# A change to a kernel

A Trainium2 kernel in raw Bass. Each change is traced through the code before it is run; then its result is given, and at the end why.

## The inputs

From the reference program:

~~~python
kernel_name = 'mk_perceiver_d1_seqx_r2_b2b66c'
~~~

The reference program's inputs, by name, type and shape:

~~~text
x: float32 [1, 256, 512]
ctx_1024: float32 [1, 25088, 512]
L0_xattn_Wq: float32 [512, 512]
L0_xattn_Wk: float32 [512, 512]
L0_xattn_Wv: float32 [512, 512]
L0_xattn_Wo: float32 [512, 512]
L0_attn_Wqk: float32 [512, 1024]
L0_attn_bqk: float32 [1024]
L0_attn_Wv: float32 [512, 512]
L0_attn_bv: float32 [512]
L0_attn_Wn: float32 [512, 16]
L0_attn_bn: float32 [16]
L0_attn_Wo: float32 [512, 512]
L0_attn_bo: float32 [512]
L0_ffn_w1_w: float32 [2048, 512]
L0_ffn_w1_s: float32 [2048]
L0_ffn_w2_w: float32 [2048, 512]
L0_ffn_w2_s: float32 [2048]
L0_ffn_h1_w: float32 [2048, 2048]
L0_ffn_h1_s: float32 [2048]
L0_ffn_h2_w: float32 [2048, 2048]
L0_ffn_h2_s: float32 [2048]
L0_ffn_w3_w: float32 [512, 2048]
L0_ffn_w3_s: float32 [512]
~~~

## The kernel

This version passes the check below. Parts that the changes do not touch are left out, as marked.

~~~python
from contextlib import ExitStack
import numpy as np
import concourse.bass as bass
from concourse import mybir
F32 = mybir.dt.float32
F32R = mybir.dt.float32r
I32 = mybir.dt.int32
BF16 = mybir.dt.bfloat16
ALU = mybir.AluOpType
ACT = mybir.ActivationFunctionType
P = 128
L = 256
E = 512
S = 25088
H = 16
D = E // H
HID = 2048
KE = E // P
KH = HID // P
LT = L // P
HG = P // D
G = H // HG
CH = 512
NC = S // CH
TC = CH // P
HE = E // 2
HS = CH // 2
# ... lines 28 to 30 left out
def f32(ap):
    return ap.bitcast(F32)
class Chain:
    def __init__(self, engine, sem):
        self.engine, self.sem, self.n = engine, sem, 0
    def add(self, instruction):
# ... lines 37 to 41 left out
class Layernorm:
    def __init__(self, nc, dve, x, xn, stats, mv, chain, var_ready, sd_ready, done):
        self.nc, self.dve, self.x, self.xn, self.stats, self.mv = nc, dve, x, xn, stats, mv
        self.chain, self.var_ready, self.sd_ready, self.done = chain, var_ready, sd_ready, done
    def sums(self, a, at, part, source=None):
        source = self.x[:, a, at] if source is None else source
        self.chain.wait(self.chain.add(self.nc.vector.bn_stats(self.stats[:, part, :], source)))
    def variance(self, a, parts):
        self.nc.vector.bn_aggr(self.mv[:, a, 0:2], self.stats[:, parts, :]).then_inc(self.var_ready, 1)
    def moments(self, a):
        self.sums(a, slice(0, E), a)
        self.variance(a, a)
# ... lines 54 to 62 stand in the diff
    nc.scalar.activation(mv[:, a, 2:3], mv[:, a, 1:2], ACT.Sqrt, bias=keep["eps"][:]).then_inc(sd_ready, 1)
def table(nc, keep, function):
    one = keep["one"]
    keep["tables"] += 1
    nc.scalar.activation(one[:, keep["tables"]:keep["tables"] + 1], one[:, 0:1], function)
def keep_clock(nc, keep, to, n):
    zeros = keep["zeros"]
    for _ in range(n):
        nc.tensor.matmul(to, zeros[:, 0:P], zeros[:], start=True, stop=True, skip_group_check=True)
def apart(nc, to, rows, n, offset):
    for _ in range(n):
        nc.tensor.matmul(to[:, 0:L], rows[:, 0:P], rows[:, P + offset // 4:P + offset // 4 + L],
                         start=True, stop=True, skip_group_check=True)
def cross_attention(nc, x, ctxT, wqT, wkT, wvT, woT, wqk, wv, bv, wo, w_all, biases, keep):
    ident, x1, qst, next_weights = keep["ident"], keep["x1"], keep["rows"][0], keep["weights"][1]
    with ExitStack() as stack:
        def sb(name, shape, dt=F32):
            return stack.enter_context(nc.sbuf_tensor(name, shape, dt))
        sem, block = keep["sem"], keep["block"]
# ... lines 82 to 93 left out
        parts_r, parts = keep["two_types"](stack, "parts", [P, 4, 2, HS])
# ... lines 95 to 98 left out
        stats, mv = sb("ln_stats", [P, LT, 6]), sb("ln_mv", [P, LT, 4])
        zeros = keep["zeros"]
        piece, bias, bits = next_weights[:, 3, 2:4, :].bitcast(I32), tmp[:].rearrange("p k n -> p (k n)"), keep["bits"]
# ... lines 102 to 119 left out
        xn = probs[:, 5, :].rearrange("p (a n) -> p a n", a=LT)
        spare = kst_f32[:, 1, :, :, :, :].rearrange("p i j r n -> p (i j r n)")
        wk_sum = spare[:, 0:2048].rearrange("p (i k n) -> p i k n", i=4, k=2)
        xnT = spare[:, 2048:3072].rearrange("p (k l) -> p k l", k=KE)
# ... lines 124 to 128 left out
        sc = [stack.enter_context(nc.psum_tensor(f"sc{i}", [P, HG * L], F32)) for i in range(2)]
        kp = stack.enter_context(nc.psum_tensor("kp", [P, CH], F32))
        vp = stack.enter_context(nc.psum_tensor("vp", [P, E], F32))
        acc = stack.enter_context(nc.psum_tensor("acc", [P, G, L], F32))
# ... lines 133 to 137 left out
        ident_zero, const_ready, chain = sem("ident_zero"), sem("const_ready"), sem("dve_chain")
        var_ready, sd_ready, xn_ready = sem("var_ready"), sem("sd_ready"), sem("xn_ready")
        xnT_made, xnT_ready, q_made = sem("xnT_made"), sem("xnT_ready"), sem("q_made")
        one_ready, zeros_ready, rows_zero = sem("one_ready"), sem("zeros_ready"), sem("rows_zero")
        xn1_ready, xn1T_made, xn1T_ready = sem("xn1_ready"), sem("xn1T_made"), sem("xn1T_ready")
        bv_loaded, v1_made, v1_ready = sem("bv_loaded"), sem("v1_made"), sem("v1_ready")
# ... lines 144 to 146 left out
        x_step, x_hi, x_ready = sem("x_step"), sem("x_hi"), sem("x_ready")
# ... lines 148 to 152 left out
        k0_made, v0_made, v0_saved = sem("k0_made"), sem("v0_made"), sem("v0_saved")
        v_made, vt_saved, v11_saved, v_sum = sem("v_made"), sem("vt_saved"), sem("v11_saved"), sem("v_sum")
# ... lines 155 to 161 stand in the diff
        wo_hi, xn1T_hi = sem("wo_hi"), sem("xn1T_hi")
        x_rows = x[0].rearrange("(a p) n -> p a n", p=P)
        SCALE = float(D) ** -0.5
# ... lines 165 to 171 stand in the diff
        def w_part(w, w_of, lower_left, s, n):
            if n <= 4:
# ... lines 174 to 184 left out
        def v_at(par, q):
            i, j = QUADRANT[q]
            return v[:, par, 2 * j:2 * j + 2, HE * i:HE * (i + 1)]
        BY_HALF = [(t, g) for half, groups in enumerate(((0, 1, 2, 3), (2, 3, 0, 1))) for pair in (groups[:2], groups[2:])
                   for t in (2 * half, 2 * half + 1) for g in pair]
        GROUPS_DONE = (2, 3, 0, 1)
        N = TC * G
        PLACE = (4, 5, 2, 3, 6, 7, 8, 0, 1)
        def unit_of(par, n):
# ... lines 194 to 201 stand in the diff
            return before + 1 - N * (1 - par)
        SUMS = {3: ("t", 3), 4: ("t", 2), 5: ("t", 1), 6: (2, 2), 7: (3, 3)}
        K_PART = {"t": 0, 1: 0, 2: 2, 3: 1}
# ... lines 205 to 216 left out
        def _(sp):
            for j in range(2):
                sp.dma_start(quarter(wk_raw, 0, j), quarter(wkT, 0, j)).then_inc(wk_loaded[j], 16)
            sp.dma_start(wk_raw[:, :, HE:E], wkT[:, :, HE:E]).then_inc(wk_loaded[2], 16)
            sp.dma_start(wv_raw[:, :, 0:HE], wvT[:, :, 0:HE]).then_inc(wv_loaded[0], 16)
            sp.dma_start(x_sb, x_rows).then_inc(x_loaded, 16)
            sp.dma_start(wv_raw[:, :, HE:E], wvT[:, :, HE:E]).then_inc(wv_loaded[1], 16)
            sp.dma_start(raw[:, :, HS:CH], ctxT[0][:, :, HS:CH]).then_inc(ctx0_loaded[2], 16)
            sp.dma_start(wq_raw, wqT).then_inc(wq_loaded, 16)
            def stack_hi(m, q):
# ... lines 227 to 231 left out
                for j in range(HG):
                    sp.dma_start(f32(kst[0:D, half, i, j, :, :]), f32(kr_hi[D * j:D * (j + 1), q % 2, :, :])).then_inc(hi_moved[q], 16)
# ... lines 234 to 241 left out
            def stack_twice(m, q):
                i, half = QUADRANT[q]
                to = f32(kst[:, half, i, :, :, :])
# ... lines 245 to 252 left out
            def stack_queries():
                to = f32(qst[:, :, :, :])
# ... lines 255 to 298 left out
        def _(act):
# ... lines 300 to 394 left out
            def seed(to, a, summed):
                act.wait_ge(x_loaded, 32)
                act.wait_ge(summed, (NC - 1) * 5)
                nc.scalar.activation(to[:], x1[:, a, :], ACT.Copy).then_inc(x_seeded, 1)
# ... lines 399 to 450 left out
            table(nc, keep, ACT.Sqrt)
            for a in range(LT):
# ... lines 453 to 461 stand in the diff
        def _(dve):
            own = Chain(dve, chain)
            norm = Layernorm(nc, dve, x_sb, xn, stats, mv, own, var_ready, sd_ready, 0)
            def x_sums(n, i):
                b11, b12, b21, b22 = (quarter(raw, j, k) for k in range(2) for j in range(2))
                if i == 3:
                    nc.vector.tensor_tensor(b11, b12, b11, ALU.subtract).then_inc(x_step, 1)
                    dve.wait_ge(x_step, n * 4 + 1)
                    nc.vector.tensor_tensor(tmp[:], b22, b11, ALU.subtract).then_inc(x_step, 1)
                    dve.wait_ge(x_step, n * 4 + 2)
                elif i == 4:
                    nc.vector.tensor_tensor(b12, b22, b12, ALU.subtract).then_inc(x_step, 1)
                    dve.wait_ge(x_step, n * 4 + 3)
                elif i == 5:
                    nc.vector.tensor_tensor(tmp[:], b21, tmp[:], ALU.subtract).then_inc(x_step, 1)
                    dve.wait_ge(x_step, n * 4 + 4)
            def x_rest(n, i):
                dve.wait_ge(x_hi, n * 7 + i)
                nc.vector.tensor_tensor(xc[:, i - 1, :, 1, :], x_source(raw, i), f32(xc[:, i - 1, :, 0, :]),
                                        ALU.subtract).then_inc(x_ready, 1)
            def x_combo(m, i, first=False):
# ... lines 483 to 491 left out
                nc.vector.tensor_copy(xc[:, i - 1, :, 0, :], x_source(raw, i)).then_inc(x_hi, 1)
                x_rest(m - 1, i)
            def wk_rest(n):
                dve.wait_ge(wk_hi, n)
                source, to = w_part(wk_raw, wk, 0, wk_sum, n)
                nc.vector.tensor_tensor(to[:, :, 1, :], source, f32(to[:, :, 0, :]), ALU.subtract).then_inc(wk_ready, 1)
            def wv_rest(n):
                dve.wait_ge(wv_hi, n)
                source, to = w_part(wv_raw, wv_c, 1, wv_sum, n)
# ... lines 501 to 641 left out
            def later_round(to, source, n):
                nc.vector.tensor_copy(to, source).then_inc(later_hi, 1)
                dve.wait_ge(later_hi, n)
            def later_rest(parts_of, source, at, ready):
                hi, lo = parts_of
                nc.vector.tensor_tensor(lo[:, at], source[:, at], f32(hi[:, at]), ALU.subtract).then_inc(ready, 1)
# ... lines 648 to 658 left out
            later_rest(keep["wn_parts"], keep["wn"], slice(0, KE), wn_split)
            dve.wait_ge(piece_used, UNITS * TC + 1)
            for n, g in enumerate(GROUPS_DONE):
                dve.wait_ge(probs_used, NC * N - (0 if g < 2 else TC))
                nc.vector.tensor_copy(oT[0][:, g, :], acc[:, g, :]).then_inc(o_hi, 1)
                dve.wait_ge(o_hi, n + 1)
                nc.vector.tensor_tensor(oT[1][:, g, :], acc[:, g, :], f32(oT[0][:, g, :]),
                                        ALU.subtract).then_inc(o_saved, 1)
            dve.wait_ge(x_loaded, 32)
            norm = Layernorm(nc, dve, x1, keep["xn"], stats, mv, own, var_ready, sd_ready, LT)
            def projected(a, made):
# ... lines 670 to 694 stand in the diff
        @block.tensor
        def _(pe):
            pe.wait_ge(zeros_ready, 1)
            keep_clock(nc, keep, kp[:], 8)
            for b in range(G * L // 512):
                nc.tensor.matmul(acc[:, 2 * b:2 * b + 2, :], zeros[:, 0:P], zeros[:], start=True, stop=True,
                                 skip_group_check=True)
            pe.wait_ge(rows_zero, 1)
            apart(nc, vp, v_r[:, 0, 0, :], 4, 64)
            def transposed(a):
                pe.wait_ge(xn_ready, a + 1)
# ... lines 706 to 709 left out
            TERMS = ((0, 0), (1, 0), (0, 1))
# ... lines 711 to 855 left out
            def one(c, par, first, k_next, split_next, looped):
# ... lines 857 to 968 left out
                    odd()
                else:
# ... lines 971 to 1010 stand in the diff
    w_rounded, w_split = keep["w_rounded"], keep["w_split"]
    SW = L + P
    with ExitStack() as stack:
        def sb(name, shape, dt=F32):
            return stack.enter_context(nc.sbuf_tensor(name, shape, dt))
        sem, block = keep["sem"], keep["block"]
        TERMS = ((0, 0), (1, 0), (0, 1))
        wn_parts, bqk_sb, bn_sb, bo_sb = keep["wn_parts"], keep["bqk"], keep["bn"], sb("bo_sb", [P, E])
        bn_neg = sb("bn_neg", [H, 1])
        xnT = keep["xnT"]
        qT = sb("qT", [P, G, L])
        v = keep["v"]
        kT = keep["rows"][1][:, 3, :, :]
        xn = kT.rearrange("p g l -> p (g l)").rearrange("p (a n) -> p a n", a=LT)
        heads_r, n_parts = sb("heads_r", [H, G, P], F32R), [sb(f"n_part{b}", [H, L], F32R) for b in range(2)]
# ... lines 1026 to 1032 stand in the diff
        qk_p = [stack.enter_context(nc.psum_tensor(f"qk_p{i}", [P, 2, L], F32)) for i in range(2)]
        st_p = stack.enter_context(nc.psum_tensor("st_p", [P, HG, 512], F32))
        xT_psum = stack.enter_context(nc.psum_tensor("xT_psum", [P, LT, E], F32))
        cx_p = xT_psum[:, :, :].rearrange("p a n -> p (a n)").rearrange("p (g l) -> p g l", g=G)
        rows_p, n_p = cx_p, st_p[0:H, 0, 0:L]
        def norm_of(a):
            return xT_psum[:, a, :].rearrange("p (k l) -> p k l", k=KE)
        HALVES = (slice(0, HE), slice(HE, E))
        PARTS = ((0, slice(0, E)), (1, HALVES[0]), (1, HALVES[1]))
# ... lines 1042 to 1047 stand in the diff
        mask_one, heads_one, heads_step, const_ready = (
            sem("mask_one"), sem("heads_one"), sem("heads_step"), sem("const2_ready"))
        chain, var_ready, sd_ready, shift_ready = sem("chain2"), sem("var2"), sem("sd2"), sem("shift2_ready")
        xn_ready = [sem(f"xn2_ready{a}") for a in range(LT)]
# ... lines 1052 to 1054 left out
        st_made, st_ready, cx_made, cx_ready = sem("st_made"), sem("st_ready"), sem("cx_made"), sem("cx_ready")
        cx_hi, cx_split = sem("cx_hi"), sem("cx_split")
        low_bits_ready, differs_ready, inexact_ready = sem("low_bits_ready"), sem("differs_ready"), sem("inexact_ready")
        rows_zero = sem("rows2_zero")
        ones_ready, inexact_made = sem("ones_ready"), sem("inexact_made")
# ... lines 1060 to 1066 stand in the diff
            sp.dma_start(bo_sb[:], bo.partition_broadcast(P)).then_inc(bo_loaded, 16)
            for i, s in enumerate(scales):
                sp.dma_start(keep["scales"][:, i, :], s).then_inc(keep["scales_loaded"], 16)
            sp.dma_start(keep["s3"][:], s3.partition_broadcast(P)).then_inc(keep["scales_loaded"], 16)
            sp.wait_ge(keep["v1_made"], LT)
            sp.dma_start(raw[:, 0, :], w_all[0]).then_inc(raw_loaded[0], 16)
            sp.wait_ge(qk_made, G)
# ... lines 1074 to 1076 left out
        def _(pool):
            pool.wait_ge(keep["o_projected"], LT)
            nc.gpsimd.memset(ones[:], 1.0).then_inc(ones_ready, 1)
            nc.gpsimd.memset(f32(rows_of_zeros[:]), 0.0).then_inc(rows_zero, 1)
            nc.gpsimd.memset(heads[:], 1.0).then_inc(heads_one, 1)
            nc.gpsimd.memset(mask[:], 1.0).then_inc(mask_one, 1)
            pool.wait_ge(heads_one, 1)
            nc.gpsimd.affine_select(out=heads[:], in_=heads[:], compare_op=ALU.is_ge, fill=0.0, base=0,
                                    pattern=[[P, G], [1, P]], channel_multiplier=-D).then_inc(heads_step, 1)
            pool.wait_ge(heads_step, 1)
# ... lines 1087 to 1099 stand in the diff
                                     bias=bqk_sb[:, g:g + 1]).then_inc(q_ready, 1)
                if g == 0:
                    act.wait_ge(bn_ready, 1)
                    act.wait_ge(n_made, 1)
                    nc.scalar.activation(n_inv[:], n_p, ACT.Exp, bias=bn_neg[:], scale=-1.0).then_inc(n_ready, 1)
                    table(nc, keep, ACT.Sqrt)
# ... lines 1106 to 1111 stand in the diff
            def seed(n, read, count):
                a, at = PARTS[n]
                act.wait_ge(read, count)
                nc.scalar.activation(out_p[n], x1[:, a, at], ACT.Copy).then_inc(x_seeded, 1)
# ... lines 1116 to 1132 stand in the diff
                act.wait_ge(xT_made, n + 1)
                nc.scalar.activation(x_part(x_hi, n), xT_p[n], ACT.Copy).then_inc(x_rounded, 1)
            table(nc, keep, ACT.Silu)
        @block.vector
        def _(dve):
            dve.wait_ge(bias_loaded, 16 * 3)
            nc.vector.tensor_scalar_mul(bn_neg[:], bn_sb[:], -1.0).then_inc(bn_ready, 1)
            def keys(g):
                dve.wait_ge(q_ready, g + 1)
# ... lines 1142 to 1150 stand in the diff
            def context_rest(g):
                dve.wait_ge(cx_hi, g + 1)
                nc.vector.tensor_tensor(cT_parts[1][:, g, :], cT[:, g, :], f32(cT_parts[0][:, g, :]),
                                        ALU.subtract).then_inc(cx_split, 1)
# ... lines 1155 to 1160 left out
            dve.wait_ge(const_ready, 1)
# ... lines 1162 to 1164 left out
            nc.vector.tensor_copy(n_parts[0][:], n_inv[:]).then_inc(n_hi, 1)
            dve.wait_ge(n_hi, 1)
# ... lines 1167 to 1178 stand in the diff
            keys(3)
            masked(2)
# ... lines 1181 to 1186 left out
            dve.wait_ge(cx_made, G)
# ... lines 1188 to 1192 left out
            nc.vector.tensor_copy(keep["any_inexact"][:], st_p[0:1, 0, 0:1]).then_inc(keep["inexact_ready"], 1)
            own = Chain(dve, chain)
            norm = Layernorm(nc, dve, x2, xn, stats, mv, own, var_ready, sd_ready, 0)
            def summed(n):
                dve.wait_ge(out_made, n + 1)
                norm.sums(*PARTS[n], n, out_p[n])
            def residual(n):
                a, at = PARTS[n]
# ... lines 1201 to 1217 stand in the diff
                dve.wait_ge(x_rounded, n + 1)
                nc.vector.tensor_tensor(x_part(x_lo, n), xT_p[n], f32(x_part(x_hi, n)),
                                        ALU.subtract).then_inc(keep["x_split"], 1)
        @block.tensor
        def _(pe):
            pe.wait_ge(keep["wq_split"], 1)
            pe.wait_ge(keep["wk_split"], 1)
            def queries_keys(g):
# ... lines 1226 to 1228 left out
                for b, parts_of in enumerate((keep["wq"], keep["wk"])):
                    for w, x in TERMS:
                        for k in range(KE):
                            last = nc.tensor.matmul(qk_p[g % 2][:, b, :], parts_of[w][:, k, g * P:(g + 1) * P],
                                                    xnT[x][:, k, :], start=b + k + w + x == 0,
                                                    stop=x == 1 and k == KE - 1, skip_group_check=True)
                last.then_inc(qk_made, 1)
            def scores(g):
# ... lines 1237 to 1254 stand in the diff
                    for j in range(HG):
                        h = g * HG + j
# ... lines 1257 to 1263 stand in the diff
            for w, x in TERMS:
                for k in range(KE):
                    last = nc.tensor.matmul(n_p, wn_parts[w][:, k, :], xnT[x][:, k, :],
                                            start=k + w + x == 0, stop=x == 1 and k == KE - 1)
            last.then_inc(n_made, 1)
# ... lines 1269 to 1274 stand in the diff
            last.then_inc(rows_made, 1)
            scores(0)
            queries_keys(2)
            scores(1)
            queries_keys(3)
            scores(2)
            weigh(0)
            weigh(1)
            scores(3)
            weigh(2)
            pe.wait_ge(keep["wo_split"], 1)
            pe.wait_ge(q_ready, G)
            pe.wait_ge(k_ready, G)
            def project(n, groups):
                a, at = PARTS[n]
# ... lines 1290 to 1301 left out
            nc.tensor.matmul(st_p[0:1, 0, 0:1], inexact[:], ones[:], start=True, stop=True).then_inc(inexact_made, 1)
# ... lines 1303 to 1307 left out
            apart(nc, st_p[:, 1, :], rows_of_zeros, 8, 0)
            def transpose_norm(n):
                a, slices = (0, range(KE)) if n == 0 else (1, range(2 * n - 2, 2 * n))
                if n == 0:
                    pe.wait_ge(xn_ready[0], 1)
                else:
                    pe.wait_ge(xn_ready[1], n)
                for k in slices:
# ... lines 1316 to 1322 stand in the diff
UH = KH
U3 = KH // 4
RING = 4
AHEAD = 2
# ... lines 1327 to 1343 left out
def mlp(nc, w_all, out, keep):
    x2, raw, raw_loaded = keep["x2"], keep["raw"], keep["raw_loaded"]
    w_hi, w_lo, w_rounded, w_split = keep["w_hi"], keep["w_lo"], keep["w_rounded"], keep["w_split"]
    with ExitStack() as stack:
        def sb(name, shape, dt=F32):
            return stack.enter_context(nc.sbuf_tensor(name, shape, dt))
        sem, block = keep["sem"], keep["block"]
# ... lines 1351 to 1357 left out
        ps = [stack.enter_context(nc.psum_tensor(f"ps{i}", [P, 2, L], F32)) for i in range(4)]
        py = [stack.enter_context(nc.psum_tensor(f"py{i}", [P, E], F32)) for i in range(LT)]
        scales_loaded, stored = keep["scales_loaded"], sem("stored")
        sums_ready, act_ready, hf_ready = sem("sums_ready"), sem("act_ready"), sem("hf_ready")
# ... lines 1362 to 1406 left out
        def _(dve):
            dve.wait_ge(scales_loaded, 16 * 5)
            def hidden(exact):
                n = 1 if exact else UNIT
                for u in range(AHEAD):
                    dve.wait_ge(w_rounded, u + 1)
                    nc.vector.tensor_tensor(w_lo[:, u, 0:n], raw[:, u, 0:n], f32(w_hi[:, u, 0:n]),
                                            ALU.subtract).then_inc(w_split, 1)
                def w_rest(layer, i, q):
                    at = (q + AHEAD) % RING
                    dve.wait_ge(w_rounded, i * RING + (FIRST[layer] + q + AHEAD + 1))
                    nc.vector.tensor_tensor(w_lo[:, at, 0:n], raw[:, at, 0:n], f32(w_hi[:, at, 0:n]),
                                            ALU.subtract).then_inc(w_split, 1)
                def h_split(n, o, slot, to):
                    nc.vector.tensor_copy(h_hi[to][:, bass.ds(o, 1), :], hf[:, slot:slot + 1, :]).then_inc(h_rounded, 1)
                    dve.wait_ge(h_rounded, n + 1)
                    nc.vector.tensor_tensor(h_lo[to][:, bass.ds(o, 1), :], hf[:, slot:slot + 1, :],
                                            f32(h_hi[to][:, bass.ds(o, 1), :]), ALU.subtract).then_inc(h_ready, 1)
                def one(layer, i, q):
                    if not (layer == 4 and q + AHEAD >= U3):
                        w_rest(layer, i, q)
                    if layer == 1:
                        for n in (2 * (i * RING + q), 2 * (i * RING + q) + 1):
# ... lines 1430 to 1432 left out
                            nc.vector.scalar_tensor_tensor(out=hf[:, n % 2, :], in0=ps[n % 4][:, 1, :],
                                                           scalar=scale[:, 1, n:n + 1], in1=gate[:, n % 2, :],
                                                           op0=ALU.mult, op1=ALU.mult).then_inc(hf_ready, 1)
                            dve.wait_ge(hf_ready, n + 1)
                            h_split(n, n, n % 2, 0)
                    elif layer < 4:
                        n = i * RING + (TILE0[layer] + q)
# ... lines 1440 to 1445 stand in the diff
                    dve.wait_ge(y_step, a + 1)
                    nc.vector.tensor_tensor(y[:, a, :], y[:, a, :], x2[:, a, :], ALU.add).then_inc(y_ready, 1)
# ... lines 1448 to 1454 left out
        def _(pe):
            def multiply(exact):
# ... lines 1457 to 1463 stand in the diff
                        hi = w_hi[:, q, :].rearrange("p (w o k n) -> p w o k n", w=2, o=2, k=KE)
# ... lines 1465 to 1470 stand in the diff
                                m = 0
                                for wt, x in terms(hi, lo, keep["x_hi"], keep["x_lo"]):
                                    for k in (0, 2, 1, 3):
                                        last = nc.tensor.matmul(ps[n % 4][:, w, :], wt[:, w, o, k, :], x[:, k, :],
                                                                start=m == 0, stop=m == passes * KE - 1)
                                        m += 1
                            last.then_inc(sums_ready, 1)
                    elif layer < 4:
                        hi = w_hi[:, q, :].rearrange("p (k n) -> p k n", k=KH)
                        lo = w_lo[:, q, :].rearrange("p (k n) -> p k n", k=KH)
# ... lines 1481 to 1490 left out
                        last.then_inc(sums_ready, 1)
                    else:
                        hi = w_hi[:, q, :].rearrange("p (k n) -> p k n", k=4)
                        lo = w_lo[:, q, :].rearrange("p (k n) -> p k n", k=4)
                        pe.wait_ge(h_ready, 2 * KH + 4 * q + 4)
                        for a in range(LT):
                            rows = slice(a * P, (a + 1) * P)
# ... lines 1498 to 1513 left out
def build(nc, x, ctxT, wqT, wkT, wvT, woT, wqk, bqk, wv, bv, wn, bn, wo, bo,
          w_all, s1, s2, sh1, sh2, s3, out):
    with ExitStack() as stack:
        def sb(name, shape, dt=F32):
            return stack.enter_context(nc.sbuf_tensor(name, shape, dt))
        def sem(name):
            return stack.enter_context(nc.semaphore(name))
# ... lines 1521 to 1525 left out
        keep = {"ident": sb("ident", [P, P]), "x1": sb("x1", [P, LT, E]), "bits": sb("bits", [P, PIECE], I32),
                "zeros": sb("zeros", [P, 512], BF16), "one": sb("one", [P, 8]), "tables": 0, "eps": sb("eps", [P, 1]),
                "weights": two_types(stack, "weights", [P, 4, KE, E]), "rows": two_types(stack, "rows", [P, HG, G, L]), "two_types": two_types,
                "wv_loaded": sem("wvs_ld"), "wq_loaded": sem("wqs_ld"), "wk_loaded": sem("wks_ld"), "wo_split": sem("wos_split"), "wo_loaded": sem("wos_ld"),
                "sem": sem, "block": stack.enter_context(nc.Block())}
        rows = keep["rows"][1]
# ... lines 1532 to 1537 left out
                 "x2": sb("x2", [P, LT, E]), "raw": sb("w_raw", [P, RING, UNIT]),
                 "before_w_hi": sb("before_w_hi", [P, 120]), "w_hi": sb("w_hi", [P, RING, UNIT], F32R), "w_lo": sb("w_lo", [P, RING, UNIT], F32R),
                 "scales": sb("scales", [P, 4, KH]), "s3": sb("s3_sb", [P, E]), "scales_loaded": sem("scales_ld"),
                 "x_hi": keep["rows"][0][:, 0, :, :], "x_lo": keep["rows"][0][:, 1, :, :], "x_split": sem("x_split"),
# ... lines 1542 to 1583 left out
~~~

## The check

Each version is built for the chip and then run in the instruction-level simulator with its race detector on. The run must end, and the outputs must be finite and agree with the reference within bounds. A version can fail by a data race, a semaphore race, a deadlock, NaN or inf, wrong values, a read of memory that it has not written, or a refusal by the build. The simulator fills memory that was never written with NaN and refuses most reads of bytes that still belong to an earlier tile.

## Change 1, to the kernel above

~~~diff
--- before.py
+++ after.py
@@ -54,9 +54,10 @@
     def inverse(self, a):
         self.dve.wait_ge(self.sd_ready, self.done + a + 1)
         self.chain.wait(self.chain.add(self.nc.vector.reciprocal(self.mv[:, a, 3:4], self.mv[:, a, 2:3])))
-    def normalised(self, a, at, xn_ready):
+    def normalised(self, a, at, xn_ready, source=None):
         mv = self.mv
-        self.nc.vector.tensor_scalar(self.xn[:, a, at], self.x[:, a, at], mv[:, a, 0:1], mv[:, a, 3:4],
+        source = self.x[:, a, at] if source is None else source
+        self.nc.vector.tensor_scalar(self.xn[:, a, at], source, mv[:, a, 0:1], mv[:, a, 3:4],
                                      ALU.subtract, ALU.mult).then_inc(xn_ready, 1)
 def root(nc, act, keep, mv, var_ready, sd_ready, done, a):
     act.wait_ge(var_ready, done + a + 1)
@@ -155,7 +156,7 @@
         scores_ready, probs_ready, probs_used = sem("scores_ready"), sem("probs_ready"), sem("probs_used")
         piece_loaded = [sem(f"piece_loaded{i}") for i in range(2)]
         piece_used = sem("piece_used")
-        o_hi, o_saved, o_projected, x1_ready = sem("o_hi"), sem("o_saved"), sem("o_projected"), sem("x1_ready")
+        o_hi, o_saved, o_projected = sem("o_hi"), sem("o_saved"), sem("o_projected")
         x_seeded = sem("x_seeded")
         later_hi, wo_split, wv_split = sem("later_hi"), sem("wo_split"), sem("wv_split")
         wq_split, wk_split, wn_split = sem("wq_split"), sem("wk_split"), sem("wn_split")
@@ -165,7 +166,7 @@
         MOVED = HG * 16
         keep |= {"wq_split": wq_split, "wk_split": wk_split, "wn_split": wn_split, "wo_hi": wo_hi, "v1_made": v1_made}
         keep |= {"v_made": v_made, "v_sum": v_sum, "o_projected": o_projected, "v1_ready": v1_ready,
-                 "xn1T_ready": xn1T_ready}
+                 "xn1T_ready": xn1T_ready, "projected": (kp, vp)}
         def quarter(w, i, j):
             return w[:, 2 * j:2 * j + 2, HE * i:HE * (i + 1)]
         FIRST_W, COMBOS = ((0, 0), (0, 1), (1, 0), (1, 1)), (6, 3, 4, 7)
@@ -194,8 +195,11 @@
             return n + N * (1 - par)
         def place(par, n):
             return PLACE[unit_of(par, n) % RING_U]
-        def transposed_norm(a):
-            return sc[0][:, a * E:(a + 1) * E].rearrange("p (k l) -> p k l", k=KE)
+        HALVES = (slice(0, HE), slice(HE, E))
+        def transposed_norm(a, h):
+            return sc[h][:, a * E:a * E + 2 * P].rearrange("p (k l) -> p k l", k=2)
+        def v_sums(a):
+            return acc[:, 2 * a:2 * a + 2, :].rearrange("p g l -> p (g l)")
         def weighed_of(par, n):
             u = unit_of(par, n)
             before = u - RING_U if u >= RING_U else max(w for w in range(2 * N) if w % RING_U == u) - 2 * N
@@ -453,9 +457,10 @@
                 root(nc, act, keep, mv, var_ready, sd_ready, LT, a)
                 if a == LT - 1:
                     table(nc, keep, ACT.Exp)
-                act.wait_ge(xn1T_made, a + 1)
-                nc.scalar.activation(keep["xnT"][0][:, :, a * P:(a + 1) * P], transposed_norm(a),
-                                     ACT.Copy).then_inc(xn1T_hi, 1)
+                for h in range(2):
+                    act.wait_ge(xn1T_made, 2 * a + h + 1)
+                    nc.scalar.activation(keep["xnT"][0][:, 2 * h:2 * h + 2, a * P:(a + 1) * P], transposed_norm(a, h),
+                                         ACT.Copy).then_inc(xn1T_hi, 1)
             act.wait_ge(keep["wo_loaded"], 16)
             nc.scalar.activation(keep["wo"][0], next_weights[:, 3], ACT.Copy).then_inc(wo_hi, 1)
         @block.vector
@@ -670,25 +675,27 @@
                 dve.wait_ge(o_projected, a + 1)
                 norm.sums(a, slice(0, E), a, made[:])
                 norm.variance(a, a)
-                nc.vector.tensor_copy(x1[:, a, :], made[:]).then_inc(x1_ready, 1)
-                dve.wait_ge(x1_ready, a + 1)
+            def normalised(a, made):
+                norm.inverse(a)
+                for at in HALVES:
+                    norm.normalised(a, at, xn1_ready, made[:, at])
             def xnT_rest(a):
-                dve.wait_ge(xn1T_hi, a + 1)
                 at = slice(a * P, (a + 1) * P)
-                nc.vector.tensor_tensor(keep["xnT"][1][:, :, at], transposed_norm(a), f32(keep["xnT"][0][:, :, at]),
-                                        ALU.subtract).then_inc(xn1T_ready, 1)
+                for h in range(2):
+                    dve.wait_ge(xn1T_hi, 2 * a + h + 1)
+                    nc.vector.tensor_tensor(keep["xnT"][1][:, 2 * h:2 * h + 2, at], transposed_norm(a, h),
+                                            f32(keep["xnT"][0][:, 2 * h:2 * h + 2, at]),
+                                            ALU.subtract).then_inc(xn1T_ready, 1)
             projected(0, kp)
-            norm.inverse(0)
-            norm.normalised(0, slice(0, E), xn1_ready)
+            normalised(0, kp)
             projected(1, vp)
             xnT_rest(0)
-            norm.inverse(1)
-            norm.normalised(1, slice(0, E), xn1_ready)
+            normalised(1, vp)
             xnT_rest(1)
             dve.wait_ge(bv_loaded, 16)
-            for a, made in enumerate((kp, vp)):
+            for a in range(LT):
                 dve.wait_ge(v1_made, a + 1)
-                nc.vector.tensor_tensor(keep["v"][:, a, :], made[:], bias, ALU.add).then_inc(v1_ready, 1)
+                nc.vector.tensor_tensor(keep["v"][:, a, :], v_sums(a), bias, ALU.add).then_inc(v1_ready, 1)
                 if a == 0:
                     dve.wait_ge(wo_hi, 1)
                     later_rest(keep["wo"], next_weights[:, 3], slice(0, KE), keep["wo_split"])
@@ -971,40 +978,43 @@
                     even()
             chunks(pe, one)
             pe.wait_ge(wo_loaded, 16)
-            def transpose_norm(a):
-                pe.wait_ge(xn1_ready, a + 1)
+            def transpose_norm(a, h):
+                pe.wait_ge(xn1_ready, 2 * a + h + 1)
+                for k in range(2):
+                    last = nc.tensor.transpose(sc[h][:, a * E + k * P:a * E + (k + 1) * P],
+                                               keep["xn"][:, a, (2 * h + k) * P:(2 * h + k + 1) * P], ident[:])
+                last.then_inc(xn1T_made, 1)
+            def v_self(a):
+                at = slice(a * P, (a + 1) * P)
+                for h in range(2):
+                    pe.wait_ge(xn1T_hi, 2 * a + h + 1)
+                    for w in range(2):
+                        for k in (2 * h, 2 * h + 1):
+                            nc.tensor.matmul(v_sums(a), keep["xnT"][0][:, k, at], keep["wv"][w][:, k, :],
+                                             start=h + w + k == 0, stop=False)
+                pe.wait_ge(xn1T_ready, 2 * a + 2)
                 for k in range(KE):
-                    last = nc.tensor.transpose(sc[0][:, a * E + k * P:a * E + (k + 1) * P],
-                                               keep["xn"][:, a, k * P:(k + 1) * P], ident[:])
-                last.then_inc(xn1T_made, 1)
-            def v_self(a, to, terms):
-                for w, b in terms:
-                    if b:
-                        pe.wait_ge(xn1T_ready, a + 1)
-                    for k in range(KE):
-                        last = nc.tensor.matmul(to[:], keep["xnT"][b][:, k, a * P:(a + 1) * P], keep["wv"][w][:, k, :],
-                                                start=k + w + b == 0, stop=b == 1 and k == KE - 1)
-                if b:
-                    last.then_inc(v1_made, 1)
+                    if a == 0 and k == 2:
+                        transpose_norm(1, 0)
+                    last = nc.tensor.matmul(v_sums(a), keep["xnT"][1][:, k, at], keep["wv"][0][:, k, :],
+                                            start=False, stop=k == KE - 1)
+                last.then_inc(v1_made, 1)
             pe.wait_ge(wo_split, 1)
             pe.wait_ge(x_seeded, LT)
             for a, to in enumerate((kp, vp)):
                 for n, g in enumerate(GROUPS_DONE):
                     pe.wait_ge(o_saved, n + 1)
-                    for w, b in TERMS:
+                    for i, (w, b) in enumerate(TERMS):
+                        if a == 1 and n == G - 1 and i == 1:
+                            transpose_norm(0, 0)
                         last = nc.tensor.matmul(to[:], oT[b][:, g, a * P:(a + 1) * P], wo_x[w][:, g, :], start=False,
                                                 stop=n == G - 1 and b == 1, skip_group_check=True)
                 last.then_inc(o_projected, 1)
-            transpose_norm(0)
+            transpose_norm(0, 1)
             pe.wait_ge(wv_split, 2)
-            pe.wait_ge(x1_ready, 1)
-            pe.wait_ge(xn1T_hi, 1)
-            v_self(0, kp, TERMS[:2])
-            transpose_norm(1)
-            v_self(0, kp, TERMS[2:])
-            pe.wait_ge(x1_ready, 2)
-            pe.wait_ge(xn1T_hi, 2)
-            v_self(1, vp, TERMS)
+            v_self(0)
+            transpose_norm(1, 1)
+            v_self(1)
 def self_attention(nc, scales, s3, bo, w_all, keep):
     ident, x1, x2, x_hi, x_lo = keep["ident"], keep["x1"], keep["x2"], keep["x_hi"], keep["x_lo"]
     raw, raw_loaded, w_hi, w_lo = keep["raw"], keep["raw_loaded"], keep["w_hi"], keep["w_lo"]
@@ -1026,7 +1036,7 @@
         n_inv, heads, n_rows = sb("n_inv", [H, L]), sb("heads", [H, G, P]), sb("n_rows", [P, G, L])
         ones, inexact, differs = sb("ones", [P, 1]), sb("inexact", [P, 1]), sb("differs", [P, PIECE])
         low_bits = sb("low_bits", [P, PIECE], I32)
-        mask, st, cT = sb("mask", [P, SW]), sb("st", [P, H, SW]), sb("cT", [P, G, L])
+        mask, st, cT = sb("mask", [P, P]), sb("st", [P, H, SW]), sb("cT", [P, G, L])
         cT_parts = [sb(f"cT_part{b}", [P, G, L], F32R) for b in range(2)]
         rows_of_zeros = sb("rows_of_zeros", [P, 512], F32R)
         stats, mv = sb("ln2_stats", [P, LT + 1, 6]), sb("ln2_mv", [P, LT, 5])
@@ -1042,6 +1052,8 @@
         out_p = (qk_p[0][:].rearrange("p b n -> p (b n)"), qk_p[1][:, 0, :], st_p[:, 2, 0:HE])
         xT_p = (norm_of(0), xT_psum[:, 1, 0:2 * P].rearrange("p (k l) -> p k l", k=2),
                 st_p[:, 3, 0:2 * P].rearrange("p (k l) -> p k l", k=2))
+        def diagonals(scores):
+            return scores.rearrange("p j (b n) -> p j b n", b=SW // P)[:, :, 0:3:2, :]
         def x_part(x, n):
             return x[:, :, 0:P] if n == 0 else x[:, 2 * n - 2:2 * n, P:L]
         bias_loaded, bo_loaded = keep["bias_loaded"], sem("bo_loaded")
@@ -1060,7 +1072,8 @@
         x_seeded, heads_ready = sem("x2_seeded"), sem("heads_ready")
         n_hi, n_split = sem("n_hi"), sem("n_split")
         x1b_ready, out_made, x2_ready = sem("x1b_ready"), sem("out_made"), sem("x2_ready")
-        xT_made, x_rounded = sem("xT_made"), sem("x_rounded")
+        xT_made, x_rounded, st_copied = sem("xT_made"), sem("x_rounded"), sem("st_copied")
+        keep |= {"x_rounded": x_rounded, "x2_saved": sem("x2_saved")}
         @block.sync
         def _(sp):
             sp.wait_ge(keep["v_sum"], (NC - 1) * 5)
@@ -1087,13 +1100,14 @@
             nc.gpsimd.affine_select(out=heads[:], in_=heads[:], compare_op=ALU.is_ge, fill=0.0, base=D - 1,
                                     pattern=[[-P, G], [-1, P]], channel_multiplier=D).then_inc(const_ready, 1)
             pool.wait_ge(mask_one, 1)
-            for at in (0, L):
-                nc.gpsimd.affine_select(out=mask[:, at:at + P], in_=mask[:, at:at + P], compare_op=ALU.is_ge,
-                                        fill=0.0, base=0, pattern=[[1, P]],
-                                        channel_multiplier=-1).then_inc(const_ready, 1)
+            nc.gpsimd.affine_select(out=mask[:], in_=mask[:], compare_op=ALU.is_ge, fill=0.0, base=0,
+                                    pattern=[[1, P]], channel_multiplier=-1).then_inc(const_ready, 1)
         @block.scalar
         def _(act):
             act.wait_ge(bias_loaded, 16 * 3)
+            def unmasked(g):
+                act.wait_ge(st_made, 2 * g + 2)
+                nc.scalar.activation(st[:, g * HG:(g + 1) * HG, P:L], st_p[:, :, P:L], ACT.Copy).then_inc(st_copied, 1)
             for g in range(G):
                 act.wait_ge(qk_made, g + 1)
                 nc.scalar.activation(qT[:, g, :], qk_p[g % 2][:, 0, :], ACT.Identity,
@@ -1106,6 +1120,8 @@
                 if g == 1:
                     act.wait_ge(raw_loaded[0], 16)
                     nc.scalar.activation(w_hi[:, 0, :], raw[:, 0, :], ACT.Copy).then_inc(w_rounded, 1)
+                if g >= 1:
+                    unmasked(g - 1)
             def context_round(g):
                 act.wait_ge(cx_ready, g + 1)
                 nc.scalar.activation(cT_parts[0][:, g, :], cT[:, g, :], ACT.Copy).then_inc(cx_hi, 1)
@@ -1116,17 +1132,18 @@
             act.wait_ge(x1b_ready, LT)
             seed(0, k_ready, 3)
             seed(1, k_ready, G)
-            for g in range(2):
+            context_round(0)
+            unmasked(3)
+            context_round(1)
+            seed(2, st_ready, 2 * G)
+            for g in range(2, G):
                 context_round(g)
             act.wait_ge(raw_loaded[1], 16)
             nc.scalar.activation(w_hi[:, 1, :], raw[:, 1, :], ACT.Copy).then_inc(w_rounded, 1)
-            seed(2, st_ready, G)
-            for g in range(2, G):
-                context_round(g)
             root(nc, act, keep, mv, var_ready, sd_ready, 0, 0)
+            nc.scalar.activation(x2[:, 0, :], out_p[0], ACT.Copy).then_inc(keep["x2_saved"], 1)
             act.wait_ge(shift_ready, 1)
-            act.wait_ge(x2_ready, 1)
-            nc.scalar.activation(xn[:, 0, :], x2[:, 0, :], ACT.Identity, bias=mv[:, 0, 4:5],
+            nc.scalar.activation(xn[:, 0, :], out_p[0], ACT.Identity, bias=mv[:, 0, 4:5],
                                  scale=mv[:, 0, 3:4]).then_inc(xn_ready[0], 1)
             root(nc, act, keep, mv, var_ready, sd_ready, 0, 1)
             for n in range(3):
@@ -1142,9 +1159,12 @@
                 nc.vector.tensor_scalar_add(kT[:, g, :], qk_p[g % 2][:, 1, :],
                                             bqk_sb[:, KE + g:KE + g + 1]).then_inc(k_ready, 1)
             def masked(g):
-                dve.wait_ge(st_made, g + 1)
-                nc.vector.tensor_tensor(st[:, g * HG:(g + 1) * HG, :], st_p[:, :, 0:SW],
-                                        mask[:].unsqueeze(1).to_broadcast([P, HG, SW]), ALU.mult).then_inc(st_ready, 1)
+                for h in range(2):
+                    dve.wait_ge(st_made, 2 * g + h + 1)
+                    nc.vector.tensor_tensor(diagonals(st[:, g * HG + 2 * h:g * HG + 2 * h + 2, :]),
+                                            diagonals(st_p[:, 2 * h:2 * h + 2, 0:SW]),
+                                            mask[:].unsqueeze(1).unsqueeze(1).to_broadcast([P, 2, 2, P]),
+                                            ALU.mult).then_inc(st_ready, 1)
             def weighed(g):
                 dve.wait_ge(cx_made, g + 1)
                 nc.vector.tensor_tensor(cT[:, g, :], cx_p[:, g, :], n_rows[:, g, :], ALU.mult).then_inc(cx_ready, 1)
@@ -1167,12 +1187,12 @@
             nc.vector.tensor_tensor(n_parts[1][:], n_inv[:], f32(n_parts[0][:]), ALU.subtract).then_inc(n_split, 1)
             dve.wait_ge(bo_loaded, 16)
             for a in range(LT):
-                nc.vector.tensor_tensor(x1[:, a, :], x1[:, a, :], bo_sb[:], ALU.add).then_inc(x1b_ready, 1)
+                nc.vector.tensor_tensor(x1[:, a, :], keep["projected"][a][:], bo_sb[:], ALU.add).then_inc(x1b_ready, 1)
             keys(1)
             dve.wait_ge(rows_made, 1)
             nc.vector.tensor_copy(n_rows[:], rows_p).then_inc(rows_ready, 1)
             dve.wait_ge(rows_ready, 1)
-            dve.wait_ge(const_ready, 3)
+            dve.wait_ge(const_ready, 2)
             masked(0)
             keys(2)
             masked(1)
@@ -1201,17 +1221,16 @@
                 nc.vector.tensor_copy(x2[:, a, at], out_p[n]).then_inc(x2_ready, 1)
             summed(0)
             norm.variance(0, 0)
-            residual(0)
+            summed(1)
             norm.inverse(0)
             nc.vector.tensor_scalar(mv[:, 0, 4:5], mv[:, 0, 0:1], mv[:, 0, 3:4], -1.0,
                                     ALU.mult, ALU.mult).then_inc(shift_ready, 1)
-            summed(1)
+            residual(1)
             summed(2)
             norm.variance(1, slice(1, 3))
-            for n in range(1, 3):
-                residual(n)
+            residual(2)
             norm.inverse(1)
-            dve.wait_ge(x2_ready, 3)
+            dve.wait_ge(x2_ready, 2)
             for at in HALVES:
                 norm.normalised(1, at, xn_ready[1])
             for n in range(3):
@@ -1237,18 +1256,22 @@
                 pe.wait_ge(q_ready, g + 1)
                 pe.wait_ge(k_ready, g + 1)
                 if g:
-                    pe.wait_ge(st_ready, g)
+                    pe.wait_ge(st_copied, g)
                 else:
                     pe.wait_ge(n_ready, 1)
-                    pe.wait_ge(keep["v1_ready"], LT)
-                for j in range(HG):
-                    rows = slice(D * j, D * (j + 1))
-                    nc.tensor.matmul(st_p[:, j, 0:L], kT[rows, g, 0:P], qT[rows, g, :], start=True, stop=True)
-                    last = nc.tensor.matmul(st_p[:, j, L:SW], kT[rows, g, P:L], qT[rows, g, P:L],
-                                            start=False, stop=True, skip_group_check=True)
-                last.then_inc(st_made, 1)
+                    pe.wait_ge(x1b_ready, LT)
+                for h in range(2):
+                    if g:
+                        pe.wait_ge(st_ready, 2 * (g - 1) + h + 1)
+                    for j in (2 * h, 2 * h + 1):
+                        rows = slice(D * j, D * (j + 1))
+                        nc.tensor.matmul(st_p[:, j, 0:L], kT[rows, g, 0:P], qT[rows, g, :], start=True, stop=True)
+                        last = nc.tensor.matmul(st_p[:, j, L:SW], kT[rows, g, P:L], qT[rows, g, P:L],
+                                                start=False, stop=True, skip_group_check=True)
+                    last.then_inc(st_made, 1)
             def weigh(g):
-                pe.wait_ge(st_ready, g + 1)
+                pe.wait_ge(st_ready, 2 * g + 2)
+                pe.wait_ge(st_copied, g + 1)
                 if not g:
                     pe.wait_ge(rows_ready, 1)
                 for s in range(LT):
@@ -1257,7 +1280,7 @@
                         last = nc.tensor.matmul(cx_p[D * j:D * (j + 1), g, s * P:L], v[:, s, h * D:(h + 1) * D],
                                                 st[:, h, s * L:s * L + L - s * P], start=s == 0, stop=s == LT - 1)
                 last.then_inc(cx_made, 1)
-            pe.wait_ge(keep["xn1T_ready"], LT)
+            pe.wait_ge(keep["xn1T_ready"], 2 * LT)
             queries_keys(0)
             pe.wait_ge(bias_loaded, 16 * 3)
             pe.wait_ge(keep["wn_split"], 1)
@@ -1269,6 +1292,7 @@
             queries_keys(1)
             pe.wait_ge(n_split, 1)
             pe.wait_ge(heads_ready, 1)
+            pe.wait_ge(keep["v1_ready"], LT)
             for g in range(G):
                 for b in range(2):
                     last = nc.tensor.matmul(rows_p[:, g, :], heads_r[:, g, :], n_parts[b][:], start=b == 0, stop=b == 1)
@@ -1316,7 +1340,7 @@
                     last = nc.tensor.transpose(xT_p[n][:, k - slices[0], :], xn[:, a, k * P:(k + 1) * P], ident[:])
                 last.then_inc(xT_made, 1)
             transpose_norm(0)
-            apart(nc, st_p[:, 1, :], rows_of_zeros, 8, 320)
+            apart(nc, st_p[:, 1, :], rows_of_zeros, 4, 320)
             transpose_norm(1)
             transpose_norm(2)
 U1 = 2 * HID // (2 * 2 * P)
@@ -1440,6 +1464,7 @@
                         dve.wait_ge(act_ready, n + 1)
                         h_split(n, i * RING + q, q % 2, layer % 2 ^ 1)
                 units(dve, one)
+                dve.wait_ge(keep["x2_saved"], 1)
                 for a in range(LT):
                     dve.wait_ge(y_made, a + 1)
                     nc.vector.tensor_tensor(y[:, a, :], py[a][:], s3_sb[:], ALU.mult).then_inc(y_step, 1)
@@ -1457,7 +1482,19 @@
                 def terms(w_hi, w_lo, x_hi, x_lo):
                     return ((w_hi, x_hi), (w_hi, x_lo)) if exact else ((w_hi, x_hi), (w_lo, x_hi), (w_hi, x_lo))
                 passes = 2 if exact else 3
-                pe.wait_ge(keep["x_split"], 3)
+                def first_tile(hi, lo):
+                    for a, parts in ((0, 1), (1, 3)):
+                        rows = slice(a * P, (a + 1) * P)
+                        pe.wait_ge(keep["x_rounded"], parts)
+                        for t, (wt, x) in enumerate(terms(hi, lo, keep["x_hi"], keep["x_lo"])):
+                            if t == passes - 1:
+                                pe.wait_ge(keep["x_split"], parts)
+                            for w in range(2):
+                                for k in (0, 2, 1, 3):
+                                    last = nc.tensor.matmul(ps[0][:, w, rows], wt[:, w, 0, k, :], x[:, k, rows],
+                                                            start=a + t + w + k == 0, stop=t == passes - 1 and k == 3,
+                                                            skip_group_check=True)
+                    last.then_inc(sums_ready, 1)
                 def one(layer, i, q):
                     pe.wait_ge(w_rounded if exact else w_split, i * RING + (FIRST[layer] + q + 1))
                     if layer == 1:
@@ -1465,6 +1502,9 @@
                         lo = w_lo[:, q, :].rearrange("p (w o k n) -> p w o k n", w=2, o=2, k=KE)
                         for o in range(2):
                             n = 2 * (i * RING + q) + o
+                            if n == 0:
+                                first_tile(hi, lo)
+                                continue
                             if n >= 4:
                                 pe.wait_ge(hf_ready, n - 3)
                             for w in range(2):
~~~

### Trace

1. Hunks in order.
- `normalised` takes a `source`, now PSUM.
- `x1_ready` removed; `"projected": (kp, vp)` kept for self-attention.
- `transposed_norm(a, h)` lies in `sc[h]`, columns a·512 to a·512+256; `v_sums(a)` is bank a of `acc`.
- ACT, DVE, PE: `xn1_ready`, `xn1T_made`, `xn1T_hi`, `xn1T_ready` count 4; DVE normalises from `kp`/`vp`; `v_self` writes `acc`.
- `mask` shrinks to [P, P]; `diagonals`; `const_ready` ends at 2.
- ACT `unmasked(g)` copies `st_p[:, :, P:L]` (`st_copied`); seeds reordered; ACT copies and normalises `out_p[0]` (`x2_saved`).
- DVE `masked` in halves; `x1` formed from `projected`; residuals reordered.
- PE `scores` in halves; `v1_ready` wait moved; `apart` 4.
- MLP: `x2_saved` wait; `first_tile` in `ps[0]`.

2. PSUM map. Cross-attention: `sc0` 4 KiB, `sc1` 4 KiB, `kp` 2, `vp` 2, `acc` 4: eight banks. In declaration order `sc0` 0-1, `sc1` 2-3, `kp` 4, `vp` 5, `acc` 6-7. Self-attention: `qk_p` 0 and 1, `st_p` 2-5 (bank 2+j for `st_p[:, j]`), `xT_psum` 6-7. The allocator's placement lines are not printed; the old wait on `v1_ready` before `scores(0)` (then `kp`, `vp`) and the new one before `rows_p` (now `acc`) both fit this map.

3. Transposes in the cross tail. (0,0) goes to `sc0` bank 0, (0,1) to `sc1` bank 0, (1,0) to `sc0` bank 1, (1,1) to `sc1` bank 1: four separate banks. PE waits `xn1_ready` 1, 2, 3, 4; ACT waits `xn1T_made` 1..4; DVE waits `xn1T_hi` 1..4 before reading the same bank, so ACT and DVE never share it. Each count has one incrementing engine.

4. Deadlock in the tail? `transpose_norm(0, 0)` sits inside the a=1 projection and needs `xn1_ready` 1: `o_projected` 1 (already issued), `root` 0, `inverse(0)`. `v_self(0)` needs `xn1T_ready` 2, from `xnT_rest(0)`, after `projected(1, vp)`, which needs `o_projected` 2, issued earlier. At k=2 `transpose_norm(1, 0)` needs `normalised(1, vp)`, which needs ACT's `root` 1; ACT reaches it after `xn1T_made` 2, already raised. No cycle.

5. `v_sums` in `acc`. Earlier DVE reads of `acc` end at `o_saved` 4, which PE waited on in the projection. `start=h + w + k == 0` is set once per bank, and the interleaved transpose targets `sc0` bank 1, so the group's bits survive. DVE reads bank a after `v1_made` a+1 while PE writes the other bank. `weigh` reads `v` after the PE wait on `v1_ready` LT, which precedes `scores(0)`.

6. `keep["projected"][a][:]` read in self-attention. `kp` and `vp` were entered on cross_attention's `ExitStack`, which has closed; `st_p` now covers their banks. Who writes banks 4-5 before DVE's read? `n_p` is bank 2, `qk_p` banks 0-1; `scores(0)` now waits `x1b_ready` LT. So under this map the bytes are still the projection, written under the names `kp`, `vp`. Whether the builder accepts a handle after its context has exited is not printed, and the Trainium skill does not say. DVE's own earlier reads of `kp` are reads only. The old contents of `x1` were read by `seed`, ordered by `x_seeded` → PE → `o_projected` → DVE.

7. `unmasked(g)` against `masked(g)`. PE raises `st_made` to 2g+1 after banks j=0,1 and to 2g+2 after j=2,3.
- ACT: `act.wait_ge(st_made, 2 * g + 2)` then reads `st_p[:, :, P:L]`: all four banks, columns 128-255, all 128 partitions.
- DVE h=0: waits `st_made` 2g+1, reads `diagonals(st_p[:, 0:2, 0:SW])`: banks j=0,1, columns 0-127 and 256-383.
- DVE h=1: `dve.wait_ge(st_made, 2 * g + h + 1)` = 2g+2, reads banks j=2,3.
For g=0 both ACT and DVE h=1 are released by `st_made` 2. Is there an edge between them? Before `unmasked(0)` ACT waits on `qk_made` 2 and `raw_loaded[0]`; it has no wait on `st_ready`. Before `masked(0)` DVE waits on `q_ready` 2 (raised before `unmasked(0)`), `rows_made`, `const_ready`; nothing on `st_copied`. For g=1: `st_made` 4 frees both; DVE's `keys(2)` waited `q_ready` 3, raised by the instruction before `unmasked(1)`. For g=3: `unmasked(3)` follows `context_round(0)` and `cx_ready` 1, and DVE's lines 1181-1186 are left out. Trips 0 and 1 show no edge at all.

8. Is that a conflict? The columns are disjoint and both are reads. The Trainium skill, "PSUM — Partial Sum Buffer", states that any two different engines on one bank × quadrant at once raise `PSUM_COLLISION`, ScalarE-read with VectorE-read included and disjoint columns included, and that the colliding readers get wrong data. This kernel is raw Bass, so no tracker serialises them. ACT and DVE on banks j=2,3 are unordered and start from the same semaphore value: a PSUM bank conflict. The matching pair `keys(g)` is ordered by `dve.wait_ge(q_ready, g + 1)`, which is the edge missing here.

9. PE against those readers. `scores(g)` waits `st_copied` g, then `st_ready` 2(g-1)+h+1 before rewriting half h: g=1 needs 1, 1, 2; g=3 needs 3, 5, 6. Closed. `weigh(g)` waits `st_ready` 2g+2 and `st_copied` g+1. Values: columns 128-255 are keys 0-127 against queries 128-255, unmasked as before; blocks 0 and 2 take the triangle. `const_ready` is 1 (heads) + 1 (mask) = 2, matching the new wait.

10. ACT order. `unmasked(2)` needs `scores(2)`, which needs `st_copied` 2 and `k_ready` 3; both come earlier. `unmasked(3)` needs `scores(3)`, needing `st_copied` 3 and `st_ready` 5, 6 from `masked(2)`. `seed(2, st_ready, 2 * G)` writes bank j=2 after DVE's last read, and after ACT's own `unmasked(3)` with one activation between. No hang in the printed lines.

11. `out_p[0]` on ACT. The `x2` copy follows `root` 0, which waits `var_ready` 1, after DVE's `summed(0)` chain wait; DVE no longer reads that bank. `summed(1)` and `residual(1)` read `qk_p[1]`. `x2_ready` totals 2, and the wait is 2. `mv[:, 0, 3:5]` is covered by `shift_ready`. The MLP read of `x2[:, 0]` waits `x2_saved` 1.

12. `first_tile`. `ps[0]` is one bank with a single `start`; groups (w, rows) use disjoint columns and overwrite on clear bits. `x_rounded` 1 lies after ACT's reads of `out_p[0]`; `x_lo` is used only in the last term, behind `x_split` 1 or 3. Later tiles follow the `x_split` 3 wait. `if n == 0` needs a Python integer; `n >= 4` and `ps[n % 4]` beside it already need one.

13. Weighing. The unordered ACT and DVE reads of the `st_p` banks in steps 7-8 stand on every schedule, since no semaphore joins them, and come at the first score group. The read through the closed `kp`/`vp` handles in step 6 would come slightly earlier but rests on unseen builder behaviour, and the printed waits keep those bytes intact. The forecast is a data race by PSUM bank conflict, with a remaining chance that the detector lets two reads pass.

Verdict before the run: it fails with a data race (chance of passing: 27 in 100).

### Result

The version failed with a data race.

~~~text
PsumBankConflict: PSUM bank conflict (core 0): DVE READ(st_p) and the earlier Activation READ(st_p) both use PSUM bank 2, partitions 0-31, and nothing orders them: the earlier instruction is Activation instruction #1267 and engine DVE is only synchronized with Activation instructions through #1265.
Prior Instruction I-4901 : ACT Activation wait:S[st_made]>=2 out=[dt.float32@st_set+128:[[6144, 128], [384, 4], [1, 128]]] in=[dt.float32@st_p_set+128:[[2048, 128], [512, 4], [1, 128]], 0, 1, 0] func=ActivationFunctionType.Copy  update:S[st_copied]++1
Current Instruction I-4970 : DVE TensorTensor wait:S[st_made]>=1 out=[dt.float32@st_set:[[6144, 128], [384, 2], [256, 2], [1, 128]]] in=[dt.float32@st_p_set:[[2048, 128], [256, 4], [1, 128]], dt.float32@mask_set:[[128, 128], [0, 2], [0, 2], [1, 128]]] op=AluOpType.mult  update:S[st_ready]++1
~~~

## Trying a fix

Steps 7 and 8 found this fault. `st_made` >= 2 releases Activation's `unmasked(0)`, over all four banks; `st_made` >= 1 releases DVE's first half of `masked(0)`, which includes bank 2. Activation must instead wait for both DVE halves through `st_ready`, for every g.

~~~diff
--- before.py
+++ after.py
@@ -1107,5 +1107,5 @@
             act.wait_ge(bias_loaded, 16 * 3)
             def unmasked(g):
-                act.wait_ge(st_made, 2 * g + 2)
+                act.wait_ge(st_ready, 2 * g + 2)
                 nc.scalar.activation(st[:, g * HG:(g + 1) * HG, P:L], st_p[:, :, P:L], ACT.Copy).then_inc(st_copied, 1)
             for g in range(G):
@@ -1134,6 +1134,6 @@
             seed(1, k_ready, G)
             context_round(0)
+            context_round(1)
             unmasked(3)
-            context_round(1)
             seed(2, st_ready, 2 * G)
             for g in range(2, G):
~~~

Each ACT copy now follows both DVE reads, and PE's `st_copied` wait keeps the next scores behind it. For g = 0 to 2, `masked(g)` precedes the `keys` call needing ACT's next query. `unmasked(3)` moves beside `seed(2)`, which already waits for `st_ready` 8, so unprinted DVE lines cannot form a new cycle with `context_round(1)`. The remaining risk is a later fault that the first conflict hid. Chance of passing: 85 in 100.

The patched version failed with a data race.

~~~text
RaceCondition: Single-core race (core 0)
WRITE(st_p) without proper synchronization with prior op READ(st_p) which is Activation instruction #1276, but this WRITE is only synchronized with Activation instructions through #1271.
Prior Instruction I-4920 : ACT Activation wait:S[st_ready]>=8 out=[dt.float32@st_set+4736:[[6144, 128], [384, 4], [1, 128]]] in=[dt.float32@st_p_set+128:[[2048, 128], [512, 4], [1, 128]], 0, 1, 0] func=ActivationFunctionType.Copy  update:S[st_copied]++1
Current Instruction I-4922 : ACT Activation wait:S[st_ready]>=8 out=[dt.float32@st_p_set+1024:[[2048, 128], [1, 256]]] in=[dt.float32@x1_set+768:[[1024, 128], [1, 256]], 0, 1, 0] func=ActivationFunctionType.Copy  update:S[x2_seeded]++1
~~~

### A second try, on top of the first

The first fault is gone: the bank conflict no longer shows, and another unordered pair does. Both instructions are Activation's. I-4920 is `unmasked(3)`: it reads all four banks of `st_p` from column 128. I-4922 is `seed(2, st_ready, 2 * G)`: it writes columns 0-255 of `st_p[:, 2, :]`, offset 1024, so columns 128-255 overlap. Both wait for `st_ready` 8, which DVE raises without waiting for I-4920, so Activation is known complete only through #1271 while the read is #1276. Change 1 made Activation a reader of that bank and left `seed(2)` waiting for DVE alone; the activation that stood between them signalled nothing that `seed(2)` waited for. `seed(2)` must wait for `st_copied` 4, which also covers DVE, since I-4920 waited for `st_ready` 8. `seed(0)` and `seed(1)` are covered through `k_ready`.

~~~diff
--- before.py
+++ after.py
@@ -1136,5 +1136,5 @@
             context_round(1)
             unmasked(3)
-            seed(2, st_ready, 2 * G)
+            seed(2, st_copied, G)
             for g in range(2, G):
                 context_round(g)
~~~

`st_copied` reaches 4 only when `unmasked(3)` completes, so the seed follows Activation's read and, through it, every DVE read. That copy is issued earlier on the same engine and nothing it needs depends on the seed, so the wait adds no cycle. Later parts of change 1, the reads of `out_p[0]` and `first_tile`, have printed waits that close. The risk is a further hidden fault. Chance of passing: 85 in 100.

The patched version passed the check.

The passing run confirms both edges together; it was not a run on a chip. The patch cures both faults in the simulator. It gives up any overlap of Activation's copy with DVE's two reads of the same group, which no correct order could keep while one copy spans all four banks; it also puts the last copy behind `context_round(1)`. The first try's reason about the `keys` call holds for g = 0 and 1 only: `masked(2)` follows `keys(3)`, and no query comes after `unmasked(2)`. There is no cycle there, because the query that `keys(3)` needs is issued before `unmasked(2)`. No run tested that move alone: it guards against unprinted DVE lines. Without it the printed lines still join `unmasked(3)` and `seed(2, st_ready, 2 * G)` by no semaphore.

## Why change 1 failed

The Trainium skill, "PSUM — Partial Sum Buffer", gives the first rule: two engines on one bank × quadrant collide, reads against reads and disjoint columns included. In the passing kernel DVE alone evacuated these scores, so no second reader existed. By that page an overlap on a chip raises `PSUM_COLLISION` and returns wrong data to the readers (not run).

The second rule is that, for compute instructions of ScalarE or VectorE, a write over bytes that the same engine read earlier needs an edge from that read's completion; issue order does not count for the detector. Before the change the wait of `seed(2)` for `st_ready` covered the bank's only reader, DVE. Once Activation read the bank too, that wait left its own read out, which `st_copied` reports.

The trace in hindsight. Steps 7 and 8 decided the first fault, and they hold. Step 8 singled out the h=1 half on j=2,3; the message reports the h=0 half, which step 7 also listed. Step 10 noted that `seed(2)` follows ACT's own `unmasked(3)` with one activation between, but sought only a hang there; the first try's run reported that pair, by then adjacent, as a race. Step 2's bank map fits the first message. Step 6 rested on unseen builder behaviour: the build accepted the `keep["projected"][a][:]` read, and the patched version passed with it. Step 13's doubt is settled: the detector flags two reads.

To carry over. When a PSUM evacuation in raw Bass is split between ScalarE and VectorE, list the banks each one reads and look for a semaphore, or a chain of them, from one reader to the other. A shared wait on the producer and disjoint columns do not order two readers of one bank × quadrant. Then check that the next writer of the bank waits for the other engines' readers, and for its own engine's reads of the bytes that it overwrites.
